# Nine-tap convolution with context, then dense layer with softmax-routed LoRA and residual

A Trainium2 kernel in raw Bass, and a series of changes to it. Each change is traced through the code, then its result is given.

The kernel runs 32 tiles through a grouped convolution on PE, adds a context row on DVE, and multiplies the result by a weight matrix of four 512-column chunks, plus a routed LoRA product. Most operands are split into fp16 high parts by ACT and low parts by DVE, with power-of-two scales found by max or sum reductions. The weights stay in `W16`: the fp32 block of `wraw` lies `LAG` blocks past its fp16 slots, so splitting one block overwrites an older raw block. SP loads inputs and residuals and stores `xres`, in which DVE gathers residual, bias, `leave` and `add_lora` terms. Each engine has its own program, the first two tiles are written out, and counting semaphores such as `w_hi`, `w_lo`, `y_free` and `l_free` order everything.

## The inputs

The reference program's inputs, by name, type and shape:

~~~text
x: float32 [32, 128, 2048]
cond_128: float32 [32, 128]
fside_S_0: float32 [128]
L0_cond_weight: float32 [128, 32, 9]
L0_cond_c_weight: float32 [128, 128]
L0_ffn_W_base: float32 [2048, 2048]
L0_ffn_b_base: float32 [2048]
L0_ffn_lora_A: float32 [16, 8, 2048]
L0_ffn_lora_B: float32 [16, 2048, 8]
L0_ffn_router_W: float32 [16, 2048]
L0_ffn_router_b: float32 [16]
L0_ffn_domain_prior: float32 [16]
L0_ffn_active: int32 [4]
~~~

## The kernel

This version passes the check below. Parts that the changes do not touch are left out, as marked.

~~~python
from contextlib import ExitStack
import concourse.bass as bass
from concourse import mybir
ALU = mybir.AluOpType
ACT = mybir.ActivationFunctionType
AX = mybir.AxisListType
F32 = mybir.dt.float32
F16 = mybir.dt.float16
BF16 = mybir.dt.bfloat16
I32 = mybir.dt.int32
ABSMAX = bass.bass_isa.ReduceOp.absmax
P = 128
N = 32
L = 2048
O = 2048
G = 4
CG = 32
K = 9
R = 4
M = L // R
TAP = K + R - 1
OC = 512
NOC = O // OC
KB = L // P
MB = M // P
E = 16
EA = 4
RK = 8
ZR = EA * RK
ZC = ZR + EA
SCALING = 16.0 / 8.0
EPS = 1e-12
EXPONENT = 0x7F800000
TOP = 2.0 ** 13
UNTOP = 2.0 ** -14
FLOOR = 2.0 ** -40
LAG = 4
HUGE = 3e38
START_C = 2
START_Y = NOC
SM_STEPS = 14
def adaln_ffn(nc, xc, xr, wconv, ctx_w, bias, cw, wt, loraA, routerW, loraB, b_base, router_bp, active, out):
    ctx_rows = nc.dram_tensor("ctx_rows", (N, P), F32).ap()
    with ExitStack() as ctx:
        def sb(name, shape, dt):
            return ctx.enter_context(nc.sbuf_tensor(name, shape, dt))
        def sem(name):
            return ctx.enter_context(nc.semaphore(name))
        W16 = sb("W16", [P, (NOC * KB + LAG) * 2 * OC], F16)
        W32 = W16[:, :].bitcast(F32)
        xf = sb("xf", [P, G, M], F32)
        xh = sb("xh", [P, 2, G, M + 2], F16)
        hs = sb("hs", [P, 2, OC], F32)
        h16 = sb("h16", [P, 2, 2, KB, P], F16)
        T16 = sb("T16", [P, 2, G, TAP * CG], F16)
        A16 = sb("A16", [P, KB, 2 * ZC], F16)
        B16 = sb("B16", [3 * ZR, O], F16)
        biasb = sb("biasb", [P, O], F32)
        xres = sb("xres", [P, 2, O], F32)
        ctxb = sb("ctxb", [P, P], F32)
        ctxs = sb("ctxs", [P, P], F32)
# ... lines 62 to 66 left out
        yinv = sb("yinv", [P, 2, 8], F32)
        cst = sb("cst", [P, 16], F32)
        cmx = sb("cmx", [P, 16], F32)
        wmx = sb("wmx", [P, NOC, KB], F32)
        junk = sb("junk", [P, 2, OC], BF16)
        wam = sb("wam", [P, NOC, 2], F32)
        wsc = sb("wsc", [P, NOC, 2], F32)
        amx = sb("amx", [P, 2], F32)
        zs = sb("zs", [P, 2 * ZC], F32)
        zr = sb("zr", [P, ZR], F32)
        sm = sb("sm", [P, 26], F32)
        sel = sb("sel", [P, 3 * ZR], F32)
        picks = sb("picks", [P, 2], F32)
        selr = sb("selr", [P, EA], F32)
# ... lines 81 to 96 left out
        cw_sb = early[:, 5 * P:5 * P + CG * K]
        late = W32[:, ((NOC - 1) * KB + LAG) * OC:(NOC * KB + LAG) * OC]
        A_raw = late[:, 0:L]
        R_raw = late[0:E, L:2 * L]
# ... lines 101 to 103 left out
        Y = [ctx.enter_context(nc.psum_tensor(f"Y{i}", [P, OC], F32)) for i in range(NOC)]
        C = [ctx.enter_context(nc.psum_tensor(f"C{i}", [P, OC], F32)) for i in range(2)]
        Z = ctx.enter_context(nc.psum_tensor("Z", [P, OC], F32))
        Z1 = ctx.enter_context(nc.psum_tensor("Z1", [P, OC], F32))
        Q = Z1[:, :].bitcast(F16)
# ... lines 109 to 143 left out
        b_picked = sem("b_picked")
        b_max = sem("b_max")
        b_allmax = sem("b_allmax")
        b_scale = sem("b_scale")
        b_hi = sem("b_hi")
        b_lo = sem("b_lo")
        w_sum = sem("w_sum")
# ... lines 151 to 171 left out
        z_done = sem("z_done")
        l_undo = sem("l_undo")
        first_undo = sem("first_undo")
        sm_step = sem("sm_step")
        sm_exp = sem("sm_exp")
        z_ready = sem("z_ready")
        z_turned = sem("z_turned")
        zT_ready = sem("zT_ready")
        y_done = sem("y_done")
        l_done = sem("l_done")
        l_free = sem("l_free")
        biased = sem("biased")
        y_free = sem("y_free")
        out_done = sem("out_done")
        block = ctx.enter_context(nc.Block())
        FIRST = [(0, 0), (1, 0), (0, 1), (1, 1), (0, 2), (1, 2), (0, 3), (1, 3)]
        L_FIRST = [C[0], C[1], Z, C[0], C[1], Z, Y[0], Y[1]]
        L_BANK = [C[0], C[1], C[0], Z]
        MAX_QUARTERS = [2, 1, 1, 1]
        B_BANK = [Y[1], Z1, Y[2], Y[3]]
        def wslot(oc, kb, half):
            at = ((oc * KB + kb) * 2 + half) * OC
            return W16[:, at:at + OC]
        def wraw(oc, kb, n=1):
            at = (oc * KB + kb + LAG) * OC
            return W32[:, at:at + n * OC]
        @block.sync
        def _(sp):
            def load_ctx(n):
                row = ctx_rows[n:n + 1, :] if isinstance(n, int) else ctx_rows[bass.ds(n, 1), :]
                sp.dma_start(ctxb[:, :], row.partition_broadcast(P)).then_inc(c_in, 16)
            def load_x(n):
                sp.wait_ge(x_hi, n)
                sp.wait_ge(x_lo, n)
                sp.dma_start(xf[:, :, :], xc[n]).then_inc(x_in, 16)
                load_ctx(n)
            def load_res(n, b):
                sp.dma_start(xres[:, b, :], xr[n]).then_inc(xr_in[b], 16)
            def load_w(oc):
                for q in range(4):
                    sp.dma_start(wraw(oc, 4 * q, 4), wt[oc, :, q * 4 * OC:(q + 1) * 4 * OC]).then_inc(in_W[oc][q], 16)
            sp.dma_start(cw_sb, cw).then_inc(in_cw, 16)
            sp.dma_start(xf[:, :, :], xc[0]).then_inc(x_in, 16)
            sp.wait_ge(t_zeroed, 1)
            for r in range(R):
                sp.dma_start(T32[r * CG:(r + 1) * CG, :, r * CG:(r + K) * CG], wconv).then_inc(in_T, 16)
            sp.dma_start(A_raw, loraA).then_inc(in_A, 16)
            sp.dma_start(R_raw, routerW).then_inc(in_R, 16)
            sp.dma_start(rbp[0:E, 0:2], router_bp).then_inc(in_rb, 16)
            sp.wait_ge(ctx_stored, 16)
            load_ctx(0)
            load_w(0)
            load_x(1)
            sp.dma_start(B_raw, loraB).then_inc(in_B, 16)
            sp.dma_start(biasb[:, :], b_base.partition_broadcast(P)).then_inc(in_b, 16)
            load_w(1)
            load_w(2)
            load_res(0, 0)
            sp.wait_ge(b_picked, NOC)
            sp.wait_ge(b_max, 1)
            load_res(1, 1)
            load_x(2)
            sp.wait_ge(a_lo, 2)
            load_w(3)
            load_x(3)
            for t in range(2):
                sp.wait_ge(y_free, START_Y + 7 + t)
                sp.wait_ge(l_free, NOC * (t + 1))
                sp.wait_ge(biased, t + 1)
                for oc in range(NOC):
                    sp.dma_start(out[t, :, oc * OC:(oc + 1) * OC], xres[:, t, oc * OC:(oc + 1) * OC]).then_inc(out_done, 16)
                sp.wait_ge(out_done, 64 * (t + 1))
                load_res(t + 2, t)
            load_x(4)
            def store(t, b, oc):
                if oc < NOC - 1:
                    sp.wait_ge(l_free, 4 * t + oc + 1)
                else:
                    sp.wait_ge(y_free, 4 * t + oc + 1 + START_Y)
                sp.dma_start(out[t, :, oc * OC:(oc + 1) * OC], xres[:, b, oc * OC:(oc + 1) * OC]).then_inc(out_done, 16)
            def tile(t, b, more_x, more_res):
                store(t, b, 0)
                store(t, b, 1)
                if more_x:
                    load_x(t + 3)
                store(t, b, 2)
                store(t, b, 3)
                if more_res:
                    sp.wait_ge(out_done, 64 * (t + 1))
                    load_res(t + 2, b)
            with sp.Fori(2, N - 4, 2) as t:
                for b in range(2):
                    tile(t + b, b, True, True)
            tile(N - 4, 0, True, True)
            for t in range(N - 3, N):
                tile(t, t % 2, False, t < N - 2)
            sp.wait_ge(out_done, 64 * N)
        @block.gpsimd
        def _(pool):
# ... lines 271 to 278 left out
            def all_max(oc):
                pool.wait_ge(w_max, oc + 1)
                nc.gpsimd.partition_all_reduce(wam[:, oc, 1:2], wam[:, oc, 0:1], P, ABSMAX).then_inc(w_allmax, 1)
                pool.wait_ge(w_allmax, oc + 1)
# ... lines 283 to 294 left out
            pool.wait_ge(a_allmax, 1)
            pool.wait_ge(b_max, 1)
            nc.gpsimd.partition_all_reduce(cmx[:, 13:14], cmx[:, 5:6], P, ABSMAX).then_inc(b_allmax, 1)
            pool.wait_ge(b_allmax, 1)
            for oc in range(1, NOC):
                all_max(oc)
            with pool.Fori(2, N, 1) as n:
# ... lines 302 to 305 left out
        def _(act):
# ... lines 307 to 312 left out
            act.dma_start(ctx_rows, ctxn).then_inc(ctx_stored, 16)
            def split_x(n, b):
                act.wait_ge(x_scale, n + 1)
                nc.scalar.activation(xh[:, 0, :, 1:M + 1], xf[:, :, :], ACT.Copy, scale=sc[:, b, 1:2]).then_inc(x_hi, 1)
            def split_h(n, b, mb):
                act.wait_ge(bank_free, 4 * n + mb + 1 + START_C)
                nc.scalar.activation(h16[:, b, 0, 4 * mb:4 * mb + 4, :].rearrange("p k c -> p (k c)"), hs[:, mb % 2, :],
                                     ACT.Copy, scale=sc[:, b, 2:3]).then_inc(h_hi, 1)
            def split_w(oc, kbs):
                act.wait_ge(w_scale, oc + 1)
                for kb in kbs:
                    if oc * KB + kb >= LAG:
                        act.wait_ge(w_lo, oc * KB + kb - LAG + 1)
                    nc.scalar.activation(wslot(oc, kb, 0), wraw(oc, kb), ACT.Copy, scale=wsc[:, oc, 0:1]).then_inc(w_hi, 1)
            summed = [0]
            def sum_w(oc, qs):
                for q in qs:
                    act.wait_ge(in_W[oc][q], 16)
                    for kb in range(4 * q, 4 * q + 4):
                        summed[0] += 1
                        if summed[0] > 2:
                            act.wait_ge(w_sum, summed[0] - 2)
                        nc.scalar.activation(junk[:, summed[0] % 2, :], wraw(oc, kb), ACT.Abs,
                                             accum_out=wmx[:, oc, kb:kb + 1]).then_inc(w_sum, 1)
            def exp(t):
                act.wait_ge(sm_step, SM_STEPS * t + 4)
                nc.scalar.activation(sm[:, 8:12], sm[:, 0:4], ACT.Exp, bias=sm[:, 4:5], accum_out=sm[:, 12:13]).then_inc(sm_exp, 1)
            def copy_zT(t, b, turned):
                act.wait_ge(z_turned, turned)
                nc.scalar.copy(zT[:, b, :], Q[:, b * P:(b + 1) * P]).then_inc(zT_ready, 1)
            act.wait_ge(c_scale, 1)
            act.wait_ge(in_T, 16 * R)
            nc.scalar.activation(T16[:, 0, :, :], T32, ACT.Copy, scale=cst[:, 0:1]).then_inc(t_hi, 1)
            split_x(0, 0)
            act.wait_ge(prior_ready, 1)
            nc.scalar.activation(rbp[0:E, 2:3], rbp[0:E, 1:2], ACT.Ln).then_inc(log_ready, 1)
            act.wait_ge(ctx_stored, 16)
            split_h(0, 0, 0)
            split_h(0, 0, 1)
            sum_w(0, [2, 3])
            split_h(0, 0, 2)
            split_h(0, 0, 3)
            split_w(0, range(3 * KB // 4))
            split_w(0, range(3 * KB // 4, KB))
            split_x(1, 1)
            act.wait_ge(a_picked, 3)
            for i in range(2):
                nc.scalar.copy(AT32[:, i * KB // 2:(i + 1) * KB // 2, :],
                               Y[i + 1][:, 0:KB // 2 * ZC].rearrange("p (k c) -> p k c", c=ZC)).then_inc(a_left, 1)
            sum_w(1, [1])
            sum_w(1, [2])
            act.wait_ge(a_scale, 1)
            nc.scalar.activation(A16[:, :, 0:ZR], AT32[:, :, 0:ZR], ACT.Copy, scale=cst[:, 3:4]).then_inc(a_hi, 1)
            nc.scalar.activation(A16[:, :, ZR:ZC], AT32[:, :, ZR:ZC], ACT.Copy, scale=cst[:, 4:5]).then_inc(a_hi, 1)
            act.wait_ge(t_lo, 1)
            split_h(1, 1, 0)
            split_h(1, 1, 1)
            split_h(1, 1, 2)
            split_h(1, 1, 3)
            act.wait_ge(b_picked, NOC)
            act.wait_ge(b_scale, 1)
            for oc in range(NOC):
                nc.scalar.activation(B16[:, oc * OC:(oc + 1) * OC], B_BANK[oc][0:3 * ZR, :], ACT.Copy, scale=cst[0:3 * ZR, 5:6]).then_inc(b_hi, 1)
            sum_w(1, [3])
            exp(0)
            split_w(1, range(KB))
            sum_w(2, range(MAX_QUARTERS[2], 3))
            exp(1)
            sum_w(2, [3])
            split_w(2, range(KB))
            sum_w(3, range(MAX_QUARTERS[3], 3))
            copy_zT(0, 0, 2)
            copy_zT(1, 1, 2)
            sum_w(3, [3])
            split_w(3, range(KB))
            split_x(2, 0)
            for mb in range(MB):
                split_h(2, 0, mb)
            split_x(3, 1)
            def tile(t, b, conv, split):
                exp(t)
                if conv:
                    split_h(t + 1, 1 - b, 0)
                    split_h(t + 1, 1 - b, 1)
                copy_zT(t, b, t + 1)
                if conv:
                    split_h(t + 1, 1 - b, 2)
                    split_h(t + 1, 1 - b, 3)
                if split:
                    split_x(t + 2, b)
            with act.Fori(2, N - 2, 2) as t:
                for b in range(2):
                    tile(t + b, b, True, True)
            tile(N - 2, 0, True, False)
            tile(N - 1, 1, False, False)
        @block.vector
        def _(dve):
            step = [0]
            def link(ins):
                step[0] += 1
                ins.then_inc(dve_link, 1)
                dve.wait_ge(dve_link, step[0])
            nc.vector.memset(cmx[:, :], FLOOR).then_inc(y_free, START_Y)
            nc.vector.memset(tmp[:, :], 0.0).then_inc(bank_free, START_C)
            dve.wait_ge(in_act, 16)
# ... lines 418 to 427 left out
            link(ins)
            link(nc.vector.tensor_scalar(sel[:, 0:ZR], sel[:, 0:ZR], pcol[:, 0:1], None, ALU.is_equal))
            nc.vector.tensor_copy(sel[:, ZR:3 * ZR].rearrange("p (n c) -> p n c", n=2),
                                  sel[:, 0:ZR].rearrange("p (o c) -> p o c", o=1).to_broadcast([P, 2, ZR]))
            nc.vector.tensor_reduce(picks[:, 0:1], sel[:, 0:ZR], AX.X, ALU.max)
            nc.vector.tensor_scalar(ident[:, :], iot, pcol[:, 0:1], None, ALU.is_equal)
            nc.vector.tensor_scalar(selr[:, :], actf[:, 3, :], pcol[:, 0:1], None, ALU.is_equal).then_inc(sel_ready, 1)
            def max_x(n):
                dve.wait_ge(x_in, 16 * (n + 1))
                nc.vector.tensor_reduce(amx[:, 0:1], xf[:, :, :], AX.XY, ALU.max, apply_absolute_value=True).then_inc(x_max, 1)
            SCALE_STEPS = 5
            def scale_x(n, b):
                def wait(k):
                    dve.wait_ge(scale_step, SCALE_STEPS * n + k)
                if not (isinstance(n, int) and n == 0):
                    dve.wait_ge(h_lo, 4 * n)
                dve.wait_ge(x_allmax, n + 1)
                nc.vector.tensor_scalar(sc[:, b, 0:1], amx[:, 1:2], FLOOR, None, ALU.max).then_inc(scale_step, 1)
                wait(1)
                nc.vector.tensor_scalar(tmp[:, 0:1].bitcast(I32), sc[:, b, 0:1].bitcast(I32), EXPONENT, EXPONENT,
                                        ALU.bitwise_and, ALU.bitwise_xor)
                nc.vector.tensor_scalar(tmp[:, 1:2].bitcast(I32), sc[:, b, 0:1].bitcast(I32), EXPONENT, None, ALU.bitwise_and)
                nc.vector.tensor_scalar(tmp[:, 2:3], sc[:, b, 0:1], cmx[:, 10:11], cmx[:, 9:10], ALU.mult, ALU.add).then_inc(scale_step, 1)
                wait(2)
                nc.vector.tensor_scalar(tmp[:, 3:4].bitcast(I32), tmp[:, 2:3].bitcast(I32), EXPONENT, EXPONENT,
                                        ALU.bitwise_and, ALU.bitwise_xor)
                nc.vector.tensor_scalar(sc[:, b, 4:5].bitcast(I32), tmp[:, 2:3].bitcast(I32), EXPONENT, None, ALU.bitwise_and)
                nc.vector.tensor_scalar(sc[:, b, 1:2], tmp[:, 0:1], TOP, None, ALU.mult)
                nc.vector.tensor_scalar(tmp[:, 4:5], tmp[:, 1:2], UNTOP, cst[:, 8:9], ALU.mult, ALU.mult).then_inc(scale_step, 1)
                wait(3)
                nc.vector.tensor_scalar(sc[:, b, 3:4], tmp[:, 3:4], TOP, None, ALU.mult).then_inc(scale_step, 1)
                nc.vector.tensor_scalar(tmp[:, 5:6], sc[:, b, 1:2], cst[:, 0:1], None, ALU.mult).then_inc(scale_step, 1)
                wait(5)
                nc.vector.tensor_tensor(sc[:, b, 2:3], tmp[:, 4:5], sc[:, b, 3:4], ALU.mult).then_inc(x_scale, 1)
            def split_x(n, b):
                dve.wait_ge(x_hi, n + 1)
                nc.vector.scalar_tensor_tensor(out=xh[:, 1, :, 1:M + 1], in0=xf[:, :, :], scalar=sc[:, b, 1:2],
                                               in1=xh[:, 0, :, 1:M + 1], op0=ALU.mult, op1=ALU.subtract).then_inc(x_lo, 1)
            def scale_ctx(n):
                dve.wait_ge(c_in, 16 * (n + 1))
                nc.vector.tensor_scalar(ctxs[:, :], ctxb[:, :], tmp[:, 5:6], None, ALU.mult).then_inc(ctx_scaled, 1)
            def stage_h(n, mb):
                if mb >= 2 or not (isinstance(n, int) and n == 0):
                    dve.wait_ge(h_lo, 4 * n + mb - 1)
                if mb == 0:
                    dve.wait_ge(ctx_scaled, n + 1)
                dve.wait_ge(conv_done, 4 * n + mb + 1)
                nc.vector.tensor_tensor(hs[:, mb % 2, :].rearrange("p (r g c) -> p r g c", r=R, g=G),
                                        C[mb % 2][:, :].rearrange("p (g r c) -> p r g c", r=R, g=G),
                                        ctxs[:, :].rearrange("p (o g c) -> p o g c", o=1, g=G).to_broadcast([P, R, G, CG]),
                                        ALU.add).then_inc(bank_free, 1)
            def split_h(n, b, mb):
                dve.wait_ge(h_hi, 4 * n + mb + 1)
                nc.vector.scalar_tensor_tensor(out=h16[:, b, 1, 4 * mb:4 * mb + 4, :].rearrange("p k c -> p (k c)"), in0=hs[:, mb % 2, :],
                                               scalar=sc[:, b, 2:3], in1=h16[:, b, 0, 4 * mb:4 * mb + 4, :].rearrange("p k c -> p (k c)"),
                                               op0=ALU.mult, op1=ALU.subtract).then_inc(h_lo, 1)
            def conv_half(n, b, half):
                for mb in (2 * half, 2 * half + 1):
                    stage_h(n, mb)
                for mb in (2 * half, 2 * half + 1):
                    split_h(n, b, mb)
            def make_scales(lo, hi):
                link(nc.vector.tensor_scalar(cmx[:, 8 + lo:8 + hi], cmx[:, 8 + lo:8 + hi], FLOOR, None, ALU.max))
                nc.vector.tensor_scalar(cst[:, lo:hi].bitcast(I32), cmx[:, 8 + lo:8 + hi].bitcast(I32), EXPONENT, EXPONENT,
                                        ALU.bitwise_and, ALU.bitwise_xor)
                link(nc.vector.tensor_scalar(cst[:, 8 + lo:8 + hi].bitcast(I32), cmx[:, 8 + lo:8 + hi].bitcast(I32), EXPONENT, None,
                                             ALU.bitwise_and))
                nc.vector.tensor_scalar(cst[:, 8 + lo:8 + hi], cst[:, 8 + lo:8 + hi], UNTOP, None, ALU.mult)
                return nc.vector.tensor_scalar(cst[:, lo:hi], cst[:, lo:hi], TOP, None, ALU.mult)
            def max_w(oc, qs):
                for q in qs:
                    dve.wait_ge(in_W[oc][q], 16)
                    nc.vector.tensor_reduce(wmx[:, oc, 4 * q:4 * q + 4], wraw(oc, 4 * q, 4).rearrange("p (k o) -> p k o", k=4), AX.X,
                                            ALU.max, apply_absolute_value=True).then_inc(w_qmax, 1)
            def scale_w(oc):
                maxed = sum(MAX_QUARTERS[0:oc + 1])
                dve.wait_ge(w_qmax, maxed)
                dve.wait_ge(w_sum, KB // 4 * (4 * (oc + 1) - maxed))
                nc.vector.tensor_reduce(wam[:, oc, 0:1], wmx[:, oc, :], AX.X, ALU.max).then_inc(w_max, 1)
                dve.wait_ge(w_allmax, oc + 1)
                link(nc.vector.tensor_scalar(wam[:, oc, 1:2], wam[:, oc, 1:2], FLOOR, None, ALU.max))
                nc.vector.tensor_scalar(wsc[:, oc, 0:1].bitcast(I32), wam[:, oc, 1:2].bitcast(I32), EXPONENT, EXPONENT,
                                        ALU.bitwise_and, ALU.bitwise_xor)
                link(nc.vector.tensor_scalar(wsc[:, oc, 1:2].bitcast(I32), wam[:, oc, 1:2].bitcast(I32), EXPONENT, None,
                                             ALU.bitwise_and))
                nc.vector.tensor_scalar(wsc[:, oc, 1:2], wsc[:, oc, 1:2], UNTOP, UNTOP, ALU.mult, ALU.mult)
                nc.vector.tensor_scalar(wsc[:, oc, 0:1], wsc[:, oc, 0:1], TOP, None, ALU.mult).then_inc(w_scale, 1)
            def low_w(oc, kbs):
                dve.wait_ge(w_scale, oc + 1)
                for kb in kbs:
                    dve.wait_ge(w_hi, oc * KB + kb + 1)
                    nc.vector.scalar_tensor_tensor(out=wslot(oc, kb, 1), in0=wraw(oc, kb), scalar=wsc[:, oc, 0:1],
                                                   in1=wslot(oc, kb, 0), op0=ALU.mult, op1=ALU.subtract).then_inc(w_lo, 1)
# ... lines 521 to 556 left out
            nc.vector.tensor_reduce(cmx[:, 3:4], AT32[:, :, 0:ZR], AX.XY, ALU.max, apply_absolute_value=True)
            nc.vector.tensor_reduce(cmx[:, 4:5], AT32[:, :, ZR:ZC], AX.XY, ALU.max, apply_absolute_value=True).then_inc(a_max, 1)
            dve.wait_ge(in_B, 16)
            link(nc.vector.tensor_reduce(picks[:, 1:2], B_raw, AX.X, ALU.max, apply_absolute_value=True))
            nc.vector.tensor_scalar(cmx[:, 5:6], picks[:, 1:2], HUGE, picks[:, 0:1], ALU.min, ALU.mult).then_inc(b_max, 1)
            dve.wait_ge(a_allmax, 1)
            make_scales(3, 5).then_inc(a_scale, 1)
# ... lines 564 to 572 left out
            dve.wait_ge(a_hi, 2)
            nc.vector.scalar_tensor_tensor(out=A16[:, :, ZC:ZC + ZR], in0=AT32[:, :, 0:ZR], scalar=cst[:, 3:4],
                                           in1=A16[:, :, 0:ZR], op0=ALU.mult, op1=ALU.subtract).then_inc(a_lo, 1)
            nc.vector.scalar_tensor_tensor(out=A16[:, :, ZC + ZR:2 * ZC], in0=AT32[:, :, ZR:ZC], scalar=cst[:, 4:5],
                                           in1=A16[:, :, ZR:ZC], op0=ALU.mult, op1=ALU.subtract).then_inc(a_lo, 1)
            stage_h(1, 3)
            split_h(1, 1, 2)
            split_h(1, 1, 3)
            for oc in range(NOC):
                o = slice(oc * OC, (oc + 1) * OC)
                dve.wait_ge(b_hi, oc + 1)
                nc.vector.scalar_tensor_tensor(out=B16[ZR:2 * ZR, o], in0=B_BANK[oc][ZR:2 * ZR, :], scalar=cst[ZR:2 * ZR, 5:6],
                                               in1=B16[ZR:2 * ZR, o], op0=ALU.mult, op1=ALU.subtract).then_inc(b_lo, 1)
            max_w(1, range(MAX_QUARTERS[1]))
            scale_w(1)
            def softmax(t, b, bank=Z):
                def wait(k):
                    dve.wait_ge(sm_step, SM_STEPS * t + k)
                if not (isinstance(t, int) and t == 0):
                    dve.wait_ge(z_ready, t)
                dve.wait_ge(z_done, t + 1)
                nc.vector.tensor_scalar(yinv[:, b, 4:5], sc[:, b, 4:5], cst[:, 12:13], UNTOP, ALU.mult, ALU.mult)
                zb = bank[:, 0:2 * ZC]
                nc.vector.tensor_copy(zs[:, ZC:2 * ZC], zb[:, ZC:2 * ZC]).then_inc(sm_step, 1)
                wait(1)
                nc.vector.tensor_tensor(zs[:, 0:ZC], zb[:, 0:ZC], zs[:, ZC:2 * ZC], ALU.add).then_inc(sm_step, 1)
                wait(2)
                nc.vector.scalar_tensor_tensor(out=sm[:, 0:4], in0=zs[:, ZR:ZC], scalar=yinv[:, b, 4:5], in1=bias4[:, :],
                                               op0=ALU.mult, op1=ALU.add).then_inc(sm_step, 1)
                wait(3)
                nc.vector.tensor_reduce(sm[:, 4:5], sm[:, 0:4], AX.X, ALU.max, negate=True).then_inc(sm_step, 1)
                dve.wait_ge(sm_exp, t + 1)
                nc.vector.reciprocal(sm[:, 13:14], sm[:, 12:13]).then_inc(sm_step, 1)
                wait(5)
                nc.vector.tensor_scalar(sm[:, 16:20], sm[:, 8:12], sm[:, 13:14], cst[:, 11:12], ALU.mult, ALU.mult).then_inc(sm_step, 1)
                wait(6)
                nc.vector.tensor_tensor(zr[:, :].rearrange("p (j r) -> p j r", j=EA), zs[:, 0:ZR].rearrange("p (j r) -> p j r", j=EA),
                                        sm[:, 16:20].rearrange("p (j o) -> p j o", o=1).to_broadcast([P, EA, RK]), ALU.mult).then_inc(sm_step, 1)
                wait(7)
                nc.vector.tensor_reduce(sm[:, 20:21], zr[:, :], AX.X, ALU.max, apply_absolute_value=True).then_inc(sm_step, 1)
                wait(8)
                nc.vector.tensor_scalar(sm[:, 21:22], sm[:, 20:21], FLOOR, None, ALU.max).then_inc(sm_step, 1)
                wait(9)
                nc.vector.tensor_scalar(sm[:, 22:23].bitcast(I32), sm[:, 21:22].bitcast(I32), EXPONENT, EXPONENT,
                                        ALU.bitwise_and, ALU.bitwise_xor).then_inc(sm_step, 1)
                nc.vector.tensor_scalar(sm[:, 23:24].bitcast(I32), sm[:, 21:22].bitcast(I32), EXPONENT, None, ALU.bitwise_and).then_inc(sm_step, 1)
                wait(10)
                nc.vector.tensor_scalar(sm[:, 24:25], sm[:, 22:23], TOP, None, ALU.mult).then_inc(sm_step, 1)
                wait(11)
                nc.vector.tensor_scalar(sm[:, 25:26], sm[:, 23:24], UNTOP, cst[:, 13:14], ALU.mult, ALU.mult).then_inc(sm_step, 1)
                wait(12)
                nc.vector.tensor_scalar(zcat[:, b, 0:2 * ZR].rearrange("p (n c) -> p n c", n=2),
                                        zr[:, :].rearrange("p (o c) -> p o c", o=1).to_broadcast([P, 2, ZR]), sm[:, 24:25], None,
                                        ALU.mult).then_inc(sm_step, 1)
                wait(13)
                nc.vector.tensor_scalar(yinv[:, b, 5:6], sm[:, 25:26], sc[:, b, 4:5], UNTOP * SCALING, ALU.mult, ALU.mult).then_inc(l_undo, 1)
                wait(14)
                nc.vector.scalar_tensor_tensor(out=zcat[:, b, 2 * ZR:3 * ZR], in0=zr[:, :], scalar=sm[:, 24:25],
                                               in1=zcat[:, b, 0:ZR], op0=ALU.mult, op1=ALU.subtract).then_inc(z_ready, 1)
            def leave(t, b, oc, bank, done):
                dve.wait_ge(y_done, done)
                nc.vector.scalar_tensor_tensor(out=xres[:, b, oc * OC:(oc + 1) * OC], in0=bank[:, :], scalar=yinv[:, b, oc:oc + 1],
                                               in1=xres[:, b, oc * OC:(oc + 1) * OC], op0=ALU.mult, op1=ALU.add).then_inc(y_free, 1)
            def add_lora(t, b, oc, bank):
                dve.wait_ge(l_done, 4 * t + oc + 1)
                nc.vector.scalar_tensor_tensor(out=xres[:, b, oc * OC:(oc + 1) * OC], in0=bank[:, :], scalar=yinv[:, b, 5:6],
                                               in1=xres[:, b, oc * OC:(oc + 1) * OC], op0=ALU.mult, op1=ALU.add).then_inc(l_free, 1)
            def add_bias(b):
                nc.vector.tensor_tensor(xres[:, b, :], xres[:, b, :], biasb[:, :], ALU.add).then_inc(biased, 1)
            def first_undo_scales(oc):
                dve.wait_ge(w_scale, oc + 1)
                for t in range(2):
                    nc.vector.tensor_scalar(yinv[:, t, oc:oc + 1], wsc[:, oc, 1:2], sc[:, t, 4:5], None, ALU.mult).then_inc(first_undo, 1)
            def leave_first(i):
                t, oc = FIRST[i]
                dve.wait_ge(first_undo, 2 * (oc + 1))
                leave(t, t, oc, Y[i % NOC], i + 1)
            def add_lora_first(k):
                add_lora(k // NOC, k // NOC, k % NOC, L_FIRST[k])
            dve.wait_ge(padded, 4)
            softmax(0, 0)
            low_w(1, range(KB))
            max_w(2, range(MAX_QUARTERS[2]))
            softmax(1, 1, Z1)
            scale_w(2)
            for oc in range(3):
                first_undo_scales(oc)
            dve.wait_ge(xr_in[0], 16)
            dve.wait_ge(xr_in[1], 16)
            leave_first(0)
            leave_first(1)
            low_w(2, range(KB))
            leave_first(2)
            max_w(3, range(MAX_QUARTERS[3]))
            leave_first(3)
            scale_w(3)
            first_undo_scales(3)
            low_w(3, range(KB // 2))
            leave_first(4)
            dve.wait_ge(y_free, START_Y + 3)
            add_lora_first(0)
            add_lora_first(1)
            dve.wait_ge(y_free, START_Y + 5)
            add_lora_first(2)
            low_w(3, range(KB // 2, KB))
            max_x(2)
            leave_first(5)
            scale_x(2, 0)
            scale_ctx(2)
            for k in (3, 4, 5):
                if k == 4:
                    dve.wait_ge(y_free, START_Y + 4)
                add_lora_first(k)
            split_x(2, 0)
            dve.wait_ge(l_free, 4)
            leave_first(6)
            dve.wait_ge(y_free, START_Y + 7)
            dve.wait_ge(l_free, 6)
            add_bias(0)
            conv_half(2, 0, 0)
            conv_half(2, 0, 1)
            max_x(3)
            scale_x(3, 1)
            scale_ctx(3)
            split_x(3, 1)
            add_lora_first(6)
            leave_first(7)
            dve.wait_ge(y_free, START_Y + 8)
            add_lora_first(7)
            dve.wait_ge(l_free, 8)
            add_bias(1)
            def tile(t, b, conv, split):
                dve.wait_ge(l_free, 4 * t)
                nc.vector.tensor_scalar(yinv[:, b, 0:4], wsc[:, :, 1], sc[:, b, 4:5], None, ALU.mult)
                softmax(t, b)
                if conv:
                    conv_half(t + 1, 1 - b, 0)
                dve.wait_ge(xr_in[b], 8 * (t - b) + 16)
                add_bias(b)
                dve.wait_ge(biased, t + 1)
                leave(t, b, 0, Y[0], 4 * t + 1)
                if conv:
                    conv_half(t + 1, 1 - b, 1)
                leave(t, b, 1, Y[1], 4 * t + 2)
                dve.wait_ge(y_free, 4 * t + 1 + START_Y)
                add_lora(t, b, 0, L_BANK[0])
                if split:
                    max_x(t + 2)
                    scale_x(t + 2, b)
                    scale_ctx(t + 2)
                    split_x(t + 2, b)
                leave(t, b, 2, Y[2], 4 * t + 3)
                dve.wait_ge(y_free, 4 * t + 3 + START_Y)
                for oc in range(1, NOC):
                    add_lora(t, b, oc, L_BANK[oc])
                dve.wait_ge(l_free, 4 * t + 4)
                leave(t, b, 3, Y[3], 4 * t + 4)
            with dve.Fori(2, N - 2, 2) as t:
                for b in range(2):
                    tile(t + b, b, True, True)
            tile(N - 2, 0, True, False)
            tile(N - 1, 1, False, False)
        @block.tensor
        def _(pe):
            def conv(n, mb, free):
                pe.wait_ge(bank_free, free)
                for g in range(G):
                    o = C[mb % 2][:, g * P:(g + 1) * P]
                    for a in range(3):
                        for xp, wp in ((0, 0), (0, 1), (1, 0)):
                            mm = nc.tensor.matmul(o, xh[:, xp, g, mb * P + 2 - a:mb * P + 2 - a + P],
                                                  T16[:, wp, g, a * P:(a + 1) * P],
                                                  start=(a == 0 and xp == 0 and wp == 0), stop=(a == 2 and xp == 1))
                mm.then_inc(conv_done, 1)
            def z_products(b, kb, zbank):
                zb = zbank[:, 0:2 * ZC]
                nc.tensor.matmul(zb, h16[:, b, 0, kb, :], A16[:, kb, :], start=kb == 0, stop=False)
                return nc.tensor.matmul(zb[:, 0:ZC], h16[:, b, 1, kb, :], A16[:, kb, 0:ZC], start=False, stop=kb == KB - 1)
# ... lines 751 to 763 left out
            def turn(b, ready):
                pe.wait_ge(z_ready, ready)
                nc.tensor.transpose(Q[:, b * P:(b + 1) * P], zcat[:, b, :], ident[:, :]).then_inc(z_turned, 1)
            def lora(b, oc, bank):
                nc.tensor.matmul(bank[:, :], zT[0:3 * ZR, b, :], B16[:, oc * OC:(oc + 1) * OC], start=True, stop=True).then_inc(l_done, 1)
            pe.wait_ge(in_ctx, 32)
            pe.wait_ge(padded, 1)
# ... lines 771 to 774 left out
            def picked(kb):
                return Y[1 + kb // 8][:, (kb % 8) * ZC:(kb % 8 + 1) * ZC]
            def pick_a(kbs):
                for kb in kbs:
                    mm = nc.tensor.matmul(picked(kb)[:, 0:ZR], A_raw[:, kb * P:(kb + 1) * P], sel[:, 0:ZR], start=True, stop=True)
                mm.then_inc(a_picked, 1)
            pick_a(range(3 * KB // 4))
# ... lines 782 to 794 left out
            def first(i, fresh=False):
                t, oc = FIRST[i]
                if i >= NOC:
                    pe.wait_ge(y_free, i + 1)
                products(t, oc, Y[i % NOC], fresh=fresh, zbank=Z1 if i == 1 else None)
            pe.wait_ge(h_lo, 4)
# ... lines 801 to 816 left out
            first(1)
            pe.wait_ge(b_lo, NOC)
            first(2, fresh=True)
            first(3)
# ... lines 821 to 824 left out
            def lora_first(k):
                if k >= 3:
                    pe.wait_ge(l_free, k - 2)
                lora(k // NOC, k % NOC, L_FIRST[k])
            for k in (0, 1, 2):
# ... lines 830 to 833 left out
            first(6, fresh=True)
            pe.wait_ge(y_free, START_Y + 6)
            for k in (6, 7):
                lora_first(k)
            pe.wait_ge(x_lo, 3)
            pe.wait_ge(l_free, 5)
            for mb in range(MB):
                conv(2, mb, 2 * MB + mb + 1)
            first(7)
            def tile(t, b, more):
                def chunk(oc):
                    pe.wait_ge(y_free, 4 * t + oc + 1)
                    products(b, oc, Y[oc], zbank=Z if oc == 0 else None)
                pe.wait_ge(h_lo, 4 * (t + 1))
                pe.wait_ge(l_free, 4 * t)
                chunk(0)
                if more:
                    pe.wait_ge(x_lo, t + 2)
                    conv(t + 1, 0, 4 * (t + 1) + 1)
                    conv(t + 1, 1, 4 * (t + 1) + 2)
                chunk(1)
                turn(b, t + 1)
                if more:
                    conv(t + 1, 2, 4 * (t + 1) + 3)
                    conv(t + 1, 3, 4 * (t + 1) + 4)
                pe.wait_ge(zT_ready, t + 1)
                if more:
                    pe.wait_ge(bank_free, START_C + 4 * (t + 1) + 3)
                lora(b, 0, L_BANK[0])
                chunk(2)
                if more:
                    pe.wait_ge(bank_free, START_C + 4 * (t + 1) + 4)
                lora(b, 1, L_BANK[1])
                pe.wait_ge(l_free, 4 * t + 1)
                lora(b, 2, L_BANK[2])
                lora(b, 3, L_BANK[3])
                chunk(3)
# ... lines 871 to 875 left out
_OUT = (N, P, L)
def kernel(**inputs):
# ... lines 878 to 898 left out
    args = [nc.dram_tensor(k, v.shape, mybir.dt.from_np(v.dtype), kind="ExternalInput").ap() for k, v in arrays.items()]
    args.append(nc.dram_tensor("out", _OUT, F32, kind="ExternalOutput").ap())
# ... lines 901 to 903 left out
~~~

## The check

Each version is built for the chip and then run in the instruction-level simulator with its race detector on. The run must end, and the outputs must be finite and agree with the reference within bounds. A version can fail by a data race (a PSUM bank conflict among them), a semaphore race, a deadlock, NaN or inf, wrong values, a read of memory that it has not written, or a refusal by the build. The simulator fills memory that was never written with NaN and refuses most reads of bytes that still belong to an earlier tile.

## Change 1, to the kernel above

~~~diff
--- before.py
+++ after.py
@@ -187,7 +187,7 @@
         FIRST = [(0, 0), (1, 0), (0, 1), (1, 1), (0, 2), (1, 2), (0, 3), (1, 3)]
         L_FIRST = [C[0], C[1], Z, C[0], C[1], Z, Y[0], Y[1]]
         L_BANK = [C[0], C[1], C[0], Z]
-        MAX_QUARTERS = [2, 1, 1, 1]
+        MAX_QUARTERS = [1, 1, 1, 1]
         B_BANK = [Y[1], Z1, Y[2], Y[3]]
         def wslot(oc, kb, half):
             at = ((oc * KB + kb) * 2 + half) * OC
@@ -349,18 +349,16 @@
             act.wait_ge(ctx_stored, 16)
             split_h(0, 0, 0)
             split_h(0, 0, 1)
-            sum_w(0, [2, 3])
+            sum_w(0, range(MAX_QUARTERS[0], 4))
             split_h(0, 0, 2)
             split_h(0, 0, 3)
-            split_w(0, range(3 * KB // 4))
-            split_w(0, range(3 * KB // 4, KB))
+            split_w(0, range(KB))
             split_x(1, 1)
             act.wait_ge(a_picked, 3)
             for i in range(2):
                 nc.scalar.copy(AT32[:, i * KB // 2:(i + 1) * KB // 2, :],
                                Y[i + 1][:, 0:KB // 2 * ZC].rearrange("p (k c) -> p k c", c=ZC)).then_inc(a_left, 1)
-            sum_w(1, [1])
-            sum_w(1, [2])
+            sum_w(1, range(MAX_QUARTERS[1], 3))
             act.wait_ge(a_scale, 1)
             nc.scalar.activation(A16[:, :, 0:ZR], AT32[:, :, 0:ZR], ACT.Copy, scale=cst[:, 3:4]).then_inc(a_hi, 1)
             nc.scalar.activation(A16[:, :, ZR:ZC], AT32[:, :, ZR:ZC], ACT.Copy, scale=cst[:, 4:5]).then_inc(a_hi, 1)
@@ -372,7 +370,8 @@
             act.wait_ge(b_picked, NOC)
             act.wait_ge(b_scale, 1)
             for oc in range(NOC):
-                nc.scalar.activation(B16[:, oc * OC:(oc + 1) * OC], B_BANK[oc][0:3 * ZR, :], ACT.Copy, scale=cst[0:3 * ZR, 5:6]).then_inc(b_hi, 1)
+                nc.scalar.activation(B16[:, oc * OC:(oc + 1) * OC], B_BANK[oc][0:3 * ZR, :], ACT.Copy,
+                                     scale=cst[0:3 * ZR, 5:6]).then_inc(b_hi, 1)
             sum_w(1, [3])
             exp(0)
             split_w(1, range(KB))
@@ -384,8 +383,9 @@
             copy_zT(0, 0, 2)
             copy_zT(1, 1, 2)
             sum_w(3, [3])
-            split_w(3, range(KB))
+            split_w(3, range(3 * KB // 4))
             split_x(2, 0)
+            split_w(3, range(3 * KB // 4, KB))
             for mb in range(MB):
                 split_h(2, 0, mb)
             split_x(3, 1)
@@ -624,9 +624,8 @@
                 nc.vector.tensor_scalar(zcat[:, b, 0:2 * ZR].rearrange("p (n c) -> p n c", n=2),
                                         zr[:, :].rearrange("p (o c) -> p o c", o=1).to_broadcast([P, 2, ZR]), sm[:, 24:25], None,
                                         ALU.mult).then_inc(sm_step, 1)
-                wait(13)
+                wait(14)
                 nc.vector.tensor_scalar(yinv[:, b, 5:6], sm[:, 25:26], sc[:, b, 4:5], UNTOP * SCALING, ALU.mult, ALU.mult).then_inc(l_undo, 1)
-                wait(14)
                 nc.vector.scalar_tensor_tensor(out=zcat[:, b, 2 * ZR:3 * ZR], in0=zr[:, :], scalar=sm[:, 24:25],
                                                in1=zcat[:, b, 0:ZR], op0=ALU.mult, op1=ALU.subtract).then_inc(z_ready, 1)
             def leave(t, b, oc, bank, done):
@@ -665,41 +664,41 @@
             leave_first(2)
             max_w(3, range(MAX_QUARTERS[3]))
             leave_first(3)
+            max_x(2)
             scale_w(3)
             first_undo_scales(3)
-            low_w(3, range(KB // 2))
+            dve.wait_ge(first_undo, 2 * NOC)
+            scale_x(2, 0)
+            scale_ctx(2)
+            low_w(3, range(KB // 3))
             leave_first(4)
             dve.wait_ge(y_free, START_Y + 3)
             add_lora_first(0)
             add_lora_first(1)
             dve.wait_ge(y_free, START_Y + 5)
             add_lora_first(2)
-            low_w(3, range(KB // 2, KB))
-            max_x(2)
+            low_w(3, range(KB // 3, KB))
+            split_x(2, 0)
             leave_first(5)
-            scale_x(2, 0)
-            scale_ctx(2)
             for k in (3, 4, 5):
-                if k == 4:
-                    dve.wait_ge(y_free, START_Y + 4)
                 add_lora_first(k)
-            split_x(2, 0)
             dve.wait_ge(l_free, 4)
             leave_first(6)
-            dve.wait_ge(y_free, START_Y + 7)
-            dve.wait_ge(l_free, 6)
-            add_bias(0)
+            dve.wait_ge(y_free, START_Y + 6)
+            add_lora_first(6)
+            add_lora_first(7)
             conv_half(2, 0, 0)
             conv_half(2, 0, 1)
+            dve.wait_ge(in_b, 16)
+            dve.wait_ge(y_free, START_Y + 7)
+            add_bias(0)
             max_x(3)
             scale_x(3, 1)
             scale_ctx(3)
+            dve.wait_ge(l_free, 8)
+            leave_first(7)
             split_x(3, 1)
-            add_lora_first(6)
-            leave_first(7)
             dve.wait_ge(y_free, START_Y + 8)
-            add_lora_first(7)
-            dve.wait_ge(l_free, 8)
             add_bias(1)
             def tile(t, b, conv, split):
                 dve.wait_ge(l_free, 4 * t)
@@ -707,6 +706,8 @@
                 softmax(t, b)
                 if conv:
                     conv_half(t + 1, 1 - b, 0)
+                if split:
+                    max_x(t + 2)
                 dve.wait_ge(xr_in[b], 8 * (t - b) + 16)
                 add_bias(b)
                 dve.wait_ge(biased, t + 1)
@@ -717,7 +718,6 @@
                 dve.wait_ge(y_free, 4 * t + 1 + START_Y)
                 add_lora(t, b, 0, L_BANK[0])
                 if split:
-                    max_x(t + 2)
                     scale_x(t + 2, b)
                     scale_ctx(t + 2)
                     split_x(t + 2, b)
~~~

The change sets MAX_QUARTERS[0] to 1, moves split_x(2, 0) on ACT between two parts of split_w(3), joins softmax's last two waits, and reorders DVE's x, LoRA, leave and bias calls. Two things are to be checked: whether scale_x(2, 0) overwrites sc[:, 0, :] only after its last tile-0 read, and whether DVE signals x_scale without needing any w_hi that ACT signals later.

Tile 0's values in `sc[:, 0, :]` are read by the splits of x and h on ACT and DVE, by `softmax(0, 0)` and by four `first_undo_scales(oc)`. `scale_x(2, 0)` opens with `dve.wait_ge(h_lo, 4 * n)`, which is 8, and each `h_lo` follows an `h_hi`, so the splits of tiles 0 and 1 are done. `softmax(1, 1, Z1)` waits for `z_ready` at 1, raised after `softmax(0, 0)`'s last read. The four undo calls raise `first_undo` twice each, and `dve.wait_ge(first_undo, 2 * NOC)` takes all 8. The overwrite follows every read.

ACT raises `w_hi` 49 to 60, then `split_x(2, 0)` needs `x_scale` at 3, then 61 to 64 follow. DVE's last `low_w` before `scale_x(2, 0)` is chunk 2's, needing 48. `scale_w(3)` needs sums that ACT makes before `split_w(3)`. In return, `w_hi` 60 needs `w_lo` at 59 - 4 + 1 = 56, which `low_w(3)` reaches at kb 7 with `w_hi` 56. No circle forms. `dve.wait_ge(l_free, 8)` keeps `leave_first(7)` behind `add_lora_first(7)`, and the waits for `y_free` at `START_Y + 5` and `START_Y + 6` keep `add_lora_first(4)`, `add_lora_first(5)` and `add_lora_first(6)` behind their leaves.

Verdict: it passes the check.

Result: the version passed the check.

## Change 2, to the kernel above

~~~diff
--- before.py
+++ after.py
@@ -238,8 +238,7 @@
                 sp.wait_ge(y_free, START_Y + 7 + t)
                 sp.wait_ge(l_free, NOC * (t + 1))
                 sp.wait_ge(biased, t + 1)
-                for oc in range(NOC):
-                    sp.dma_start(out[t, :, oc * OC:(oc + 1) * OC], xres[:, t, oc * OC:(oc + 1) * OC]).then_inc(out_done, 16)
+                sp.dma_start(out[t], xres[:, t, :]).then_inc(out_done, 64)
                 sp.wait_ge(out_done, 64 * (t + 1))
                 load_res(t + 2, t)
             load_x(4)
~~~

The change replaces the four per-chunk stores of each of the first two tiles with one DMA of xres[:, t, :] that increments out_done by 64. Two things are to be checked: whether a DMA increment of 64 on out_done is accepted and complete only when the whole transfer is, and whether load_res(t + 2, t) overwrites xres[:, t, :] only after that store has read it.

SP issues the DMA from `xres[:, t, :]`, 128 partitions of 2048 fp32, to `out[t]`, which `_OUT` makes the same 128 by 2048. The Trainium skill's page "DMA: Bandwidth & Descriptors" says that for a completion increment that is a larger multiple of 16 the sequencer adds the excess, and that only the full count means all data has landed. Here 16 engines post 1 each and 48 are added. SP waits for `64 * (t + 1)` before it goes on, so a single store counts on `out_done` at a time, and 64 and 128 each stand for a whole transfer.

The line `sp.wait_ge(out_done, 64 * (t + 1))` still stands between the store and `load_res(t + 2, t)`. SP issues the load only after the store has landed, so the store has read its source by then. The waits on `y_free`, `l_free` and `biased` ahead of the store are unchanged and cover all four chunks. Four increments of 16 and one of 64 leave the same 128 for the loop's later counts.

Verdict: it passes the check.

Result: the version passed the check.

## Change 3, to the kernel above

~~~diff
--- before.py
+++ after.py
@@ -384,8 +384,9 @@
             copy_zT(0, 0, 2)
             copy_zT(1, 1, 2)
             sum_w(3, [3])
-            split_w(3, range(KB))
+            split_w(3, range(3 * KB // 4))
             split_x(2, 0)
+            split_w(3, range(3 * KB // 4, KB))
             for mb in range(MB):
                 split_h(2, 0, mb)
             split_x(3, 1)
@@ -624,9 +625,8 @@
                 nc.vector.tensor_scalar(zcat[:, b, 0:2 * ZR].rearrange("p (n c) -> p n c", n=2),
                                         zr[:, :].rearrange("p (o c) -> p o c", o=1).to_broadcast([P, 2, ZR]), sm[:, 24:25], None,
                                         ALU.mult).then_inc(sm_step, 1)
-                wait(13)
+                wait(14)
                 nc.vector.tensor_scalar(yinv[:, b, 5:6], sm[:, 25:26], sc[:, b, 4:5], UNTOP * SCALING, ALU.mult, ALU.mult).then_inc(l_undo, 1)
-                wait(14)
                 nc.vector.scalar_tensor_tensor(out=zcat[:, b, 2 * ZR:3 * ZR], in0=zr[:, :], scalar=sm[:, 24:25],
                                                in1=zcat[:, b, 0:ZR], op0=ALU.mult, op1=ALU.subtract).then_inc(z_ready, 1)
             def leave(t, b, oc, bank, done):
~~~

The change moves ACT's split_x(2, 0) ahead of the last quarter of split_w(3) and puts softmax's wait(14) before the write of yinv[:, b, 5:6], dropping wait(13). Two things are to be checked: whether wait(14) covers the write of sm[:, 25:26] that yinv reads, and whether DVE reaches scale_x(2, 0) without needing a w_hi from that last quarter.

In `softmax` fourteen instructions raise `sm_step` by one each: the write of `sm[:, 25:26]` is the 13th and the write of `zcat[:, b, 0:2 * ZR]` the 14th. `wait(14)` asks for `SM_STEPS * t + 14`, a count that needs all of them, so it includes what `wait(13)` asked for. That half of the change holds.

DVE makes chunk 3's low parts with `low_w(3, range(KB // 2))` and, after `add_lora_first(2)`, `low_w(3, range(KB // 2, KB))`. Only behind the second call stand `max_x(2)`, `leave_first(5)` and `scale_x(2, 0)`. At kb 12 that call waits for `w_hi` at 3 * 16 + 12 + 1 = 61.

ACT's shortened `split_w(3, range(3 * KB // 4))` ends with `w_hi` at 60. Next it meets `split_x(2, 0)`, which waits for `x_scale` at 3. The third increment is made by `scale_x(2, 0)`, behind kb 12 on DVE. So DVE waits for `w_hi` 61, ACT holds 61 behind `x_scale` 3, and DVE holds `x_scale` 3 behind `w_hi` 61. Neither engine can move.

Verdict: it deadlocks.

Result: the version deadlocked.

~~~text
DeadlockException: Deadlock detected!
simulate(): machine quiescent with 35 timeline(s) still parked — deadlock:
  core 0 I-1170: parked on SemWait { wait: SyncWait { sync_type: semaphore, id: 161, ant_name: Some("w_hi"), wait_mode: sem_ge_imm, wait_value: Some(61), wait_reg: None }, receive_overhead_ns: 7 }
  core 0 I-1172: parked on DeviceAcquire { device: Engine { engine: DVE, component: WAIT_STAGE }, role: OTHER, parts: DeviceParts { mask: 65535, mode: 0 } }
  core 0 I-1174: parked on DeviceAcquire { device: Engine { engine: DVE, component: WAIT_STAGE }, role: OTHER, parts: DeviceParts { mask: 65535, mode: 0 } }
  core 0 I-1176: parked on DeviceAcquire { device: Engine { engine: DVE, component: WAIT_STAGE }, role: OTHER, parts: DeviceParts { mask: 65535, mode: 0 } }
[cut]
~~~

## Change 4, on top of change 1

This one passes the check and is taken as given; a later change starts from it.

~~~diff
--- before.py
+++ after.py
@@ -34,7 +34,7 @@
 TOP = 2.0 ** 13
 UNTOP = 2.0 ** -14
 FLOOR = 2.0 ** -40
-LAG = 4
+LAG = 5
 HUGE = 3e38
 START_C = 2
 START_Y = NOC
@@ -187,7 +187,7 @@
         FIRST = [(0, 0), (1, 0), (0, 1), (1, 1), (0, 2), (1, 2), (0, 3), (1, 3)]
         L_FIRST = [C[0], C[1], Z, C[0], C[1], Z, Y[0], Y[1]]
         L_BANK = [C[0], C[1], C[0], Z]
-        MAX_QUARTERS = [1, 1, 1, 1]
+        MAX_QUARTERS = [2, 1, 1, 1]
         B_BANK = [Y[1], Z1, Y[2], Y[3]]
         def wslot(oc, kb, half):
             at = ((oc * KB + kb) * 2 + half) * OC
@@ -383,9 +383,8 @@
             copy_zT(0, 0, 2)
             copy_zT(1, 1, 2)
             sum_w(3, [3])
-            split_w(3, range(3 * KB // 4))
+            split_w(3, range(KB))
             split_x(2, 0)
-            split_w(3, range(3 * KB // 4, KB))
             for mb in range(MB):
                 split_h(2, 0, mb)
             split_x(3, 1)
@@ -624,8 +623,9 @@
                 nc.vector.tensor_scalar(zcat[:, b, 0:2 * ZR].rearrange("p (n c) -> p n c", n=2),
                                         zr[:, :].rearrange("p (o c) -> p o c", o=1).to_broadcast([P, 2, ZR]), sm[:, 24:25], None,
                                         ALU.mult).then_inc(sm_step, 1)
+                wait(13)
+                nc.vector.tensor_scalar(yinv[:, b, 5:6], sm[:, 25:26], sc[:, b, 4:5], UNTOP * SCALING, ALU.mult, ALU.mult).then_inc(l_undo, 1)
                 wait(14)
-                nc.vector.tensor_scalar(yinv[:, b, 5:6], sm[:, 25:26], sc[:, b, 4:5], UNTOP * SCALING, ALU.mult, ALU.mult).then_inc(l_undo, 1)
                 nc.vector.scalar_tensor_tensor(out=zcat[:, b, 2 * ZR:3 * ZR], in0=zr[:, :], scalar=sm[:, 24:25],
                                                in1=zcat[:, b, 0:ZR], op0=ALU.mult, op1=ALU.subtract).then_inc(z_ready, 1)
             def leave(t, b, oc, bank, done):
@@ -678,10 +678,11 @@
             dve.wait_ge(y_free, START_Y + 5)
             add_lora_first(2)
             low_w(3, range(KB // 3, KB))
+            leave_first(5)
+            for k in (3, 4):
+                add_lora_first(k)
             split_x(2, 0)
-            leave_first(5)
-            for k in (3, 4, 5):
-                add_lora_first(k)
+            add_lora_first(5)
             dve.wait_ge(l_free, 4)
             leave_first(6)
             dve.wait_ge(y_free, START_Y + 6)
~~~

## Change 5, on top of change 4

~~~diff
--- before.py
+++ after.py
@@ -349,10 +349,11 @@
             act.wait_ge(ctx_stored, 16)
             split_h(0, 0, 0)
             split_h(0, 0, 1)
-            sum_w(0, range(MAX_QUARTERS[0], 4))
+            sum_w(0, [2, 3])
             split_h(0, 0, 2)
             split_h(0, 0, 3)
-            split_w(0, range(KB))
+            split_w(0, range(3 * KB // 4))
+            split_w(0, range(3 * KB // 4, KB))
             split_x(1, 1)
             act.wait_ge(a_picked, 3)
             for i in range(2):
@@ -383,8 +384,9 @@
             copy_zT(0, 0, 2)
             copy_zT(1, 1, 2)
             sum_w(3, [3])
-            split_w(3, range(KB))
+            split_w(3, range(3 * KB // 4))
             split_x(2, 0)
+            split_w(3, range(3 * KB // 4, KB))
             for mb in range(MB):
                 split_h(2, 0, mb)
             split_x(3, 1)
@@ -623,9 +625,8 @@
                 nc.vector.tensor_scalar(zcat[:, b, 0:2 * ZR].rearrange("p (n c) -> p n c", n=2),
                                         zr[:, :].rearrange("p (o c) -> p o c", o=1).to_broadcast([P, 2, ZR]), sm[:, 24:25], None,
                                         ALU.mult).then_inc(sm_step, 1)
-                wait(13)
+                wait(14)
                 nc.vector.tensor_scalar(yinv[:, b, 5:6], sm[:, 25:26], sc[:, b, 4:5], UNTOP * SCALING, ALU.mult, ALU.mult).then_inc(l_undo, 1)
-                wait(14)
                 nc.vector.scalar_tensor_tensor(out=zcat[:, b, 2 * ZR:3 * ZR], in0=zr[:, :], scalar=sm[:, 24:25],
                                                in1=zcat[:, b, 0:ZR], op0=ALU.mult, op1=ALU.subtract).then_inc(z_ready, 1)
             def leave(t, b, oc, bank, done):
~~~

The change writes sum_w(0) with quarters [2, 3], divides split_w(0), moves ACT's split_x(2, 0) before split_w(3)'s last quarter, and joins softmax's final waits at wait(14). Two things are to be checked: whether x_scale for tile 2 is signalled before DVE needs w_hi from that quarter, and whether ACT's and DVE's quarters of wmx[:, 0, :] cover it exactly once.

ACT now raises `w_hi` 49 to 60, meets `split_x(2, 0)` with its wait for `x_scale` at 3, and then raises 61 to 64. On DVE `scale_x(2, 0)` stands ahead of `low_w(3, range(KB // 3))`, and the last `w_hi` awaited before it is chunk 2's 48. Apart from its own `scale_step` counts it waits for `h_lo` at 8 and `x_allmax` at 3, fed by `max_x(2)` further up. Only the later call, at kb 12, needs 61. In return, with `LAG` 5, ACT's block 59 waits for `w_lo` at 59 - 5 + 1 = 55, which DVE reaches at kb 6 with `w_hi` 55. No circle forms.

`MAX_QUARTERS[0]` is 2, so `range(MAX_QUARTERS[0], 4)` already meant quarters 2 and 3; the list `[2, 3]` is the same split of `wmx[:, 0, :]`, kb 8 to 15 on ACT. `scale_w(0)` awaits `w_qmax` 2 and `w_sum` 4 * (4 - 2) = 8, and ACT's two quarters give 8. The divided `split_w(0)` visits kb 0 to 11 and 12 to 15, each once, and `wait(14)` includes softmax's 13th step.

Verdict: it passes the check.

Result: the version passed the check.

## Change 6, on top of change 1

~~~diff
--- before.py
+++ after.py
@@ -664,13 +664,9 @@
             leave_first(2)
             max_w(3, range(MAX_QUARTERS[3]))
             leave_first(3)
-            max_x(2)
             scale_w(3)
             first_undo_scales(3)
-            dve.wait_ge(first_undo, 2 * NOC)
-            scale_x(2, 0)
-            scale_ctx(2)
-            low_w(3, range(KB // 3))
+            low_w(3, range(KB // 2))
             leave_first(4)
             dve.wait_ge(y_free, START_Y + 3)
             add_lora_first(0)
~~~

The change deletes max_x(2), the wait on first_undo, scale_x(2, 0) and scale_ctx(2) after leave_first(3), and lengthens the following low_w(3) call to range(KB // 2). Two things are to be checked: whether the two low_w(3) calls together visit each kb once, and whether x_max, x_scale and ctx_scaled get the increments that their waits for tile 2 require.

The first call now covers kb 0 to 7. The second, `low_w(3, range(KB // 3, KB))`, is untouched and covers kb 5 to 15, so blocks 5, 6 and 7 are visited twice.

ACT takes `w_lo` as proof that a raw block is dead. With `LAG` 4, `wslot` of block 57 (chunk 3, kb 9) lies on the raw data of block 53 (kb 5), and ACT writes it once `w_lo` is 57 - 4 + 1 = 54. The first call alone brings `w_lo` to 56. On the second visit of kb 5 DVE waits only for `w_hi` at 54, and the first call has shown it no more than 56. ACT's write of block 57, which raises 58, is unordered against this read of `wraw(3, 5)` in `W16`, and it destroys the data.

The deleted calls also take tile 2's increments of `x_max`, `x_scale` and `ctx_scaled`. ACT would stop at `split_x(2, 0)` for `x_scale` 3, and DVE at kb 12 for `w_hi` 61. The second visit of kb 5 comes ahead of kb 12, so the race is met first.

Verdict: it fails with a data race.

Result: the version failed with a data race.

~~~text
RaceCondition: Single-core race (core 0)
READ(W16) without proper synchronization with prior op WRITE(W16) which is Activation instruction #135, but this READ is only synchronized with Activation instructions through #133.
Prior Instruction I-607 : ACT Activation wait:S[w_lo]>=54 out=[dt.float16@W16_set+58368:[[69632, 128], [1, 512]]] in=[dt.float32@W16_set+31232:[[34816, 128], [1, 512]], 0, dt.float32@wsc_set+6:[[8, 128], [1, 1]], 0] func=ActivationFunctionType.Copy  update:S[w_hi]++1
[cut]
~~~

## Change 7, to the kernel above

~~~diff
--- before.py
+++ after.py
@@ -684,7 +684,6 @@
                     dve.wait_ge(y_free, START_Y + 4)
                 add_lora_first(k)
             split_x(2, 0)
-            dve.wait_ge(l_free, 4)
             leave_first(6)
             dve.wait_ge(y_free, START_Y + 7)
             dve.wait_ge(l_free, 6)
~~~

The change deletes DVE's wait for l_free to reach 4 that stood between split_x(2, 0) and leave_first(6). Two things are to be checked: whether add_lora_first(3)'s write of the last chunk of xres[:, 0, :] is complete before leave_first(6) reads that chunk, and whether add_bias(0) still follows every LoRA and leave update of xres[:, 0, :].

`add_lora_first(3)` writes the last 512 columns of `xres[:, 0, :]` and raises `l_free` to 4. `FIRST[6]` is (0, 3), so `leave_first(6)` reads and rewrites the same columns. Its own waits are `first_undo` at 8, raised by DVE before `add_lora_first(3)`, and `y_done` at 7, from PE's `first(6)`. `lora_first(k)` waits for `l_free` at `k - 2`, at most 3 up to k = 5, and `lora_first(6)`, which waits for 4, stands after `first(6)`.

Between the two DVE updates, the wait on `y_free` at `START_Y + 4` reports `leave_first(3)`, the waits on `l_done` report PE, and `x_hi` at 3 answers `scale_x(2, 0)`. All of DVE's work reported there was issued before `add_lora_first(3)`. Nothing reports that write as complete, so the read of `xres` races with it.

`add_bias(0)` still waits for `y_free` at `START_Y + 7` and `l_free` at 6, which covers seven leaves and six LoRA updates; that place holds. The Trainium skill's page "VectorE: DVE Perf Modes" measured that one intervening DVE op removes such a stale read, and three stand here, so it is the detector's rule that breaks.

Verdict: it fails with a data race.

Result: the version failed with a data race.

~~~text
RaceCondition: Single-core race (core 0)
READ(xres) without proper synchronization with prior op WRITE(xres) which is DVE instruction #254, but this READ is only synchronized with DVE instructions through #252.
Prior Instruction I-1203 : DVE TensorScalarPtr wait:S[l_done]>=4 out=[dt.float32@xres_set+1536:[[4096, 128], [1, 512]]] in=[dt.float32@C0_set:[[512, 128], [1, 512]], dt.float32@yinv_set+5:[[16, 128], [1, 1]], dt.float32@xres_set+1536:[[4096, 128], [1, 512]]] op0=AluOpType.mult reverse0=False op1=AluOpType.add reverse1=False apply_transpose=False is_tensor_scalar_addr=False is_scalar_tensor_tensor=True is_tensor_tensor_scan=False negate_second_output=False  update:S[l_free]++1
[cut]
~~~

## Change 8, to the kernel above

~~~diff
--- before.py
+++ after.py
@@ -244,10 +244,8 @@
                 load_res(t + 2, t)
             load_x(4)
             def store(t, b, oc):
-                if oc < NOC - 1:
-                    sp.wait_ge(l_free, 4 * t + oc + 1)
-                else:
-                    sp.wait_ge(y_free, 4 * t + oc + 1 + START_Y)
+                sp.wait_ge(y_free, 4 * t + oc + 1 + START_Y)
+                sp.wait_ge(l_free, 4 * t + oc + 1)
                 sp.dma_start(out[t, :, oc * OC:(oc + 1) * OC], xres[:, b, oc * OC:(oc + 1) * OC]).then_inc(out_done, 16)
             def tile(t, b, more_x, more_res):
                 store(t, b, 0)
~~~

The change makes store wait on both y_free and l_free for every chunk, where it waited on l_free for the first three and y_free for the last. Two things are to be checked: whether DVE reaches each awaited y_free and l_free count without a load that SP issues later, and whether the two counts cover every write to the stored slice of xres.

In DVE's `tile`, `leave` raises `y_free` for chunks 0 to 3 in order and `add_lora` raises `l_free` in the same order. `add_lora` of chunk 0 follows `dve.wait_ge(y_free, 4 * t + 1 + START_Y)`, and chunks 1 to 3 follow the wait for `4 * t + 3 + START_Y`. So for chunks 0 to 2 the added `y_free` count is already met when the old `l_free` count is. For chunk 3, `leave` follows `dve.wait_ge(l_free, 4 * t + 4)`, so the added `l_free` count is met before the old `y_free` one. No wait became longer. `l_free` at `4 * t + 2` needs `max_x(t + 2)`, whose load SP issued as `load_x(t + 3)` one tile earlier, or as `load_x(4)` before the loop for t = 2; the residual was loaded two tiles earlier.

Each slice of `xres[:, b, :]` takes three DVE writes: `add_bias(b)`, one `leave` and one `add_lora`. `dve.wait_ge(biased, t + 1)` puts the bias ahead of every `leave`. Counts `4 * t + oc + 1 + START_Y` and `4 * t + oc + 1` then stand for the other two, so every store follows all three writes.

Verdict: it passes the check.

Result: the version passed the check.

## Change 9, to the kernel above

~~~diff
--- before.py
+++ after.py
@@ -228,7 +228,6 @@
             load_w(2)
             load_res(0, 0)
             sp.wait_ge(b_picked, NOC)
-            sp.wait_ge(b_max, 1)
             load_res(1, 1)
             load_x(2)
             sp.wait_ge(a_lo, 2)
~~~

The change deletes SP's wait on b_max before load_res(1, 1), leaving the wait for b_picked to reach NOC. Two things are to be checked: whether DVE's tensor_reduce of B_raw is finished before load_res(1, 1) writes any bytes that B_raw shares with xres[:, 1, :], and whether the wait on b_picked covers every read of B_raw by the PE.

`B_raw` has a reader on DVE, `link(nc.vector.tensor_reduce(picks[:, 1:2], B_raw, ...))`, and the next instruction raises `b_max`. It has another on PE, the picks into the four `B_BANK` entries. The kernel above puts a wait for each reader directly before `load_res(1, 1)`, while `load_res(0, 0)` one line higher has neither, which indicates that `B_raw` lives in `xres[:, 1, :]`.

With the wait on `b_max` gone, SP issues the load once `b_picked` is 4. A pick needs `B_raw` and `sel`; it takes nothing from `picks[:, 1:2]`, which the reduce writes. Four finished picks therefore do not show that this reduce is done; DVE comes to `dve.wait_ge(in_B, 16)` only after reducing both parts of `AT32`. The DMA's write of `xres` is unordered against the reduce's read.

`b_picked` counts to `NOC`, one for each 512-column chunk, the same count on which ACT reads the banks, so PE's reads are covered. DVE's is not: residual values can enter `picks[:, 1:2]` and, through `cmx[:, 5:6]`, the maximum from which B's scale is made.

Verdict: it fails with a data race.

Result: the version failed with a data race.

~~~text
RaceCondition: Single-core race (core 0)
WRITE(xres) without proper synchronization with prior op READ(xres) which is DVE instruction #94, but this WRITE is only synchronized with DVE instructions through #90. The current op is SDMA packets on HWDGE queue of SP (qSPDynamicHW) engines 0,1,2,3,4,5,6,7,8,9,10,11,12,13,14,15 (#27 on engine 0).
Prior Instruction I-882 : DVE TensorReduce wait:S[in_B]>=16 out=[dt.float32@picks_set+1:[[2, 128], [1, 1]]] in=[dt.float32@xres_set+2048:[[4096, 128], [1, 2048]]] op=AluOpType.max axis=AxisListType.X apply_absolute_value=True  update:S[dve_link]++1
[cut]
~~~

## Change 10, on top of change 1

~~~diff
--- before.py
+++ after.py
@@ -187,7 +187,7 @@
         FIRST = [(0, 0), (1, 0), (0, 1), (1, 1), (0, 2), (1, 2), (0, 3), (1, 3)]
         L_FIRST = [C[0], C[1], Z, C[0], C[1], Z, Y[0], Y[1]]
         L_BANK = [C[0], C[1], C[0], Z]
-        MAX_QUARTERS = [1, 1, 1, 1]
+        MAX_QUARTERS = [2, 1, 1, 2]
         B_BANK = [Y[1], Z1, Y[2], Y[3]]
         def wslot(oc, kb, half):
             at = ((oc * KB + kb) * 2 + half) * OC
~~~

The change sets MAX_QUARTERS to [2, 1, 1, 2], which moves one quarter of chunk 0 and one of chunk 3 from sum_w on ACT to max_w on DVE. Two things are to be checked: whether every quarter of wmx is written by exactly one of max_w and sum_w, and whether the counts on w_qmax and w_sum that scale_w awaits match the increments made.

For chunk 3 DVE calls `max_w(3, range(MAX_QUARTERS[3]))`, now quarters 0 and 1. ACT calls `sum_w(3, range(MAX_QUARTERS[3], 3))`, now quarter 2, and `sum_w(3, [3])`. Chunks 1 and 2 keep quarter 0 on DVE and 1, 2, 3 on ACT. For chunk 0 the value is 2, as in the kernel above, and ACT's `range(2, 4)` is the same pair of quarters that the kernel above writes as `[2, 3]`. Each quarter of `wmx` has one writer.

`scale_w` forms `maxed` as 2, 3, 4 and 6 for the four chunks and awaits those counts on `w_qmax`, which `max_w` raises once a quarter. On `w_sum` it awaits 4 * (4 * (oc + 1) - maxed), that is 8, 20, 32 and 40. ACT raises `w_sum` four times a quarter: 2, 3, 3 and 2 quarters give 8, 12, 12 and 8, summing to 8, 20, 32 and 40. ACT takes the chunks in order, and `sum_w(3, [3])` precedes `split_w(3)`, so every count is reached by the right chunk and none is missing.

Verdict: it passes the check.

Result: the version passed the check.
